# A change to a kernel

A Trainium2 kernel in Tile. Each change is traced through the code before it is run; then its result is given, and at the end why.

## The inputs

From the reference program:

~~~python
kernel_name = 'mk_adaln_ffn_d2_seqx_r4_59dd1c'
~~~

The reference program's inputs, by name, type and shape:

~~~text
x: float32 [8, 256, 512]
itok_Bx257_0_4111: int32 [8, 257]
itok_B_37_3939: int32 [8]
itok_B_0_6: int32 [8]
L0_cond_Wq: float32 [512, 512]
L0_cond_Wk: float32 [256, 512]
L0_cond_Wv: float32 [256, 512]
L0_cond_Wo: float32 [512, 512]
L0_cond_q_norm_scale: float32 [64]
L0_cond_k_norm_scale: float32 [64]
L0_cond_k_blocks: float32 [4112, 4, 16, 64]
L0_cond_v_blocks: float32 [4112, 4, 16, 64]
L0_ffn_gate_w: float32 [8, 512]
L0_ffn_W: float32 [512, 512]
L0_ffn_atoms: float32 [64, 4096]
L0_ffn_expert_atom_weights: float32 [8, 64]
L0_ffn_importance: float32 [8, 4096]
L0_ffn_mask_idx: int32 [4096]
L1_cond_W: float32 [512, 512]
L1_cond_A: float32 [8, 16, 512]
L1_cond_Bm: float32 [8, 512, 16]
L1_cond_scalings: float32 [8]
L1_ffn_gate_w: float32 [512, 8]
L1_ffn_fc1_w: float32 [8, 512, 512]
L1_ffn_fc1_b: float32 [8, 512]
L1_ffn_fc2_w: float32 [8, 512, 512]
L1_ffn_fc2_b: float32 [8, 512]
L1_ffn_alpha: float32 [8]
~~~

## The kernel

This version passes the check below. Parts that the changes do not touch are left out, as marked.

~~~python
from contextlib import ExitStack
import concourse.bass as bass
import concourse.tile as tile
from concourse import mybir
from concourse.masks import make_identity
from concourse._compat import with_exitstack
F32 = mybir.dt.float32
I32 = mybir.dt.int32
F32R = mybir.dt.float32r
BF16 = mybir.dt.bfloat16
AF = mybir.ActivationFunctionType
ALU = mybir.AluOpType
AX = mybir.AxisListType
PSUM = bass.MemoryType.PSUM
DRAM = bass.MemoryType.DRAM
P = 128
B, T, D = 8, 256, 512
N = B * T
NT = N // P
NTB = N // 512
KC = D // P
H, G, HD = 8, 4, 64
HALF = HD // 2
BLOCK, NBLK, NPOOL, WIN = 16, 257, 16 * 257, 256
NCAND = WIN // BLOCK + 1
SCALE = 256.0**-0.5
EPS = 1e-6
E = 8
NS = 4096
NSC = NS // P
ATOMS = 64
NTILE = 39
SKIP = float(1 << 20)
NEG = -1e30
HUGE = 2.0**100
# ... lines 36 to 43 left out
def two_layer_kernel(ctx: ExitStack, tc: tile.TileContext, io: dict, out: list):
    nc = tc.nc
    ctx.enter_context(nc.allow_non_contiguous_dma(reason="small index, scale and bias loads"))
    const = ctx.enter_context(tc.tile_pool(name="const", bufs=1))
    dram = ctx.enter_context(tc.tile_pool(name="dram", bufs=1, space=DRAM))
    kv_new = dram.tile([N, 3 * G * HD], F32, name="kv_new")
    delta_d = dram.tile([D * D + P, E], F32, name="delta_d")
    h_d = dram.tile([N, D], F32, name="h_d")
    g_d = dram.tile([N, D], F32, name="g_d")
    y_d = dram.tile([NTILE * P, D], F32, name="y_d")
    ident = const.tile([P, P], F32, name="ident")
# ... lines 55 to 57 left out
    def constants(tmp):
# ... lines 59 to 89 left out
        for name, sign in (("below", 1), ("above", -1)):
            tri = tmp.tile([P, P], F32, name="tri", tag="tri", bufs=2)
            nc.gpsimd.memset(tri, 1.0)
            nc.gpsimd.affine_select(
# ... lines 94 to 96 left out
                fill=0.0,
# ... lines 98 to 128 left out
    def hot_tile():
        return big.tile([P, 2 * NT, P + 3 * NTILE], BF16, name="hot", tag="big")
    def dispatch(oh, ps, tag, fill=lambda n: None, hot=None, meanwhile=lambda: None):
# ... lines 132 to 147 left out
        for k in range(4):
            src, dst = scan[k % 2], scan[1 - k % 2]
            lo = pad - (1 << k)
# ... lines 151 to 164 left out
        for k in range(3):
            src, dst = ends[k % 2], ends[1 - k % 2]
            lo = 4 - (1 << k)
# ... lines 168 to 172 left out
        slot = route.tile([P, NT, E], F32, name="slot")
        nc.vector.tensor_tensor(
            slot, earlier, base[:, None, :].to_broadcast([P, NT, E]), ALU.add
        )
        own = route.tile([P, 2, NT, E], F32, name="own", tag="own")
        nc.vector.tensor_tensor(
            own, oh, slot[:, None, :, :].to_broadcast([P, 2, NT, E]), ALU.mult
        )
        pos = route.tile([P, 2 * NT], F32, name="pos")
# ... lines 182 to 184 left out
        first = route.tile([P, 2 * NT], F32, name="first")
        nc.vector.tensor_scalar(
            first, pos, P / 2 - 0.5, MAGIC * P, ALU.subtract, ALU.add
        )
        nc.vector.tensor_scalar(first, first, MAGIC * P, None, ALU.subtract)
        first_b = route.tile([P, 2 * NT], BF16, name="first_b")
        nc.vector.tensor_copy(first_b, first)
        q = route.tile([P, 2 * NT], BF16, name="q")
        nc.vector.tensor_tensor(q, pos, first, ALU.subtract)
        fill(3)
# ... lines 195 to 198 left out
        pv = ps.tile([P, 2, NTILE], F32, name="pv", tag=tag)
        CUT = 4
        step = 2 * NT // CUT
        for k in range(CUT):
            ks = slice(k * step, (k + 1) * step)
# ... lines 204 to 210 left out
            nc.vector.tensor_tensor(
# ... lines 212 to 214 left out
                ALU.mult,
            )
            nc.scalar.activation(
                val[:, ks, 1, :], ohj[:, ks, :], AF.Copy, scale=C["row"]
# ... lines 219 to 226 left out
        for k in range(2 * NT):
            if k == NT:
                fill(1)
# ... lines 230 to 236 left out
        tok = route.tile([P, 2, NTILE], F32, name="tok")
        nc.vector.tensor_copy(tok, pv)
        tokf = route.tile([P, NTILE], F32, name="tokf")
        nc.vector.scalar_tensor_tensor(
            tokf, tok[:, 0, :], float(P), tok[:, 1, :], ALU.mult, ALU.add
        )
        src_i = keep.tile([P, NTILE], I32, name="src_i")
        nc.vector.tensor_scalar(src_i, tokf, -float(P), 0.0, ALU.add, ALU.max)
        r["src"] = src_i
        done = route.tile([P, NTILE, E], F32, name="done", tag="own")
        full = [P, NTILE, E]
        nc.vector.tensor_tensor(
            done,
            end[:, None, :].to_broadcast(full),
            C["start"][:, :, None].to_broadcast(full),
            ALU.is_le,
        )
        ef = route.tile([P, NTILE], F32, name="ef")
        nc.vector.tensor_reduce(ef, done, AX.X, ALU.add)
        e_i = keep.tile([P, NTILE], I32, name="e_i")
        nc.vector.tensor_scalar(e_i, ef, float(E - 1), None, ALU.min)
# ... lines 258 to 263 stand in the diff
        (lo_eng or nc.vector).tensor_tensor(lo, src, hi, ALU.subtract)
    def passes(ps, left, right, start=True, stop=True):
        for n, (a, b) in enumerate(((0, 0), (0, 1), (1, 0))):
            last = nc.tensor.matmul(
                ps, left[a], right[b], start=(start and n == 0), stop=(stop and n == 2)
            )
        return last
    def half_tile(pool, tag="big", name="half"):
        return pool.tile([P, 2, KC, D], F32R, name=name, tag=tag)
    def gate_weights(wg, raw, gate_name, pool, ps, tag):
        gw = pool.tile([P, KC, E], F32, name="gw")
        nc.sync.dma_start(gw, io[gate_name].rearrange("(c p) e -> p c e", p=P))
        nc.gpsimd.memset(wg.bitcast(F32), 0.0)
        pw = ps.tile([P, KC, E], F32, name="pw", tag=tag)
        for m in range(KC):
# ... lines 279 to 286 left out
        split((wg[:, :, :E], wg[:, :, E : 2 * E]), pw)
        return gw
    def logits(lg, pg, tb, sb, ps, tag, sbtag):
        g = sb.tile([2 * E, 512], F32, name="g", tag=sbtag)
        nc.vector.tensor_copy(g, pg[: 2 * E, :])
        sum_logits(lg, g, tb, ps, tag)
    def sum_logits(lg, g, tb, ps, tag):
        pl = ps.tile([P, 4, 2 * E], F32, name="pl", tag=tag)
        for t in range(4):
            nc.tensor.transpose(
                pl[:, t, :], g[:, t * P : (t + 1) * P], ident[: 2 * E, : 2 * E]
            )
        nc.vector.tensor_reduce(
            lg[:, 4 * tb : 4 * tb + 4, :],
            pl.rearrange("p t (v e) -> p t e v", v=2),
            AX.X,
            ALU.add,
        )
    big = ctx.enter_context(tc.tile_pool(name="big", bufs=8))
    keep = ctx.enter_context(tc.tile_pool(name="keep", bufs=2))
    with tc.tile_pool(name="tmp", bufs=1) as tmp:
        C = constants(tmp)
    with ExitStack() as att:
        ap = att.enter_context(tc.tile_pool(name="ap", bufs=1))
        wg0 = ap.tile([P, KC, P], F32R, name="wg0")
        NCK = 2 * WIN // P
        NW = 2 * WIN // BLOCK + 1
        NCB = B * NCAND
        kv_i = ap.tile([P, B], I32, name="kv_i")
        nc.sync.dma_start(kv_i, io["kv_lens"].partition_broadcast(P))
        kvf = ap.tile([P, B], F32, name="kvf")
        nc.vector.tensor_copy(kvf, kv_i)
        slot_i = ap.tile([P, B], I32, name="slot_i")
        nc.vector.tensor_scalar(slot_i, kv_i, 4, None, ALU.arith_shift_right)
        nc.vector.tensor_scalar(slot_i, slot_i, NBLK, None, ALU.min)
        xsrc = io["xT"].rearrange("(c p) n -> p c n", p=P)
        QTs = []
        prep = {}
        with ExitStack() as proj:
            dp = proj.enter_context(tc.tile_pool(name="dp", bufs=1))
            dw = proj.enter_context(tc.tile_pool(name="dw", bufs=2))
            xp = proj.enter_context(tc.tile_pool(name="xp", bufs=2))
            idxp = proj.enter_context(tc.tile_pool(name="idxp", bufs=1))
            wp = proj.enter_context(tc.tile_pool(name="wp", bufs=1))
            qp = proj.enter_context(tc.tile_pool(name="qp", bufs=2))
            psd = proj.enter_context(tc.tile_pool(name="psd", bufs=1, space=PSUM))
            pst = proj.enter_context(tc.tile_pool(name="pst", bufs=2, space=PSUM))
            psq = proj.enter_context(tc.tile_pool(name="psq", bufs=2, space=PSUM))
            def load_x(tb):
                x2 = big.tile([P, 2, KC, 512], F32R, name="x2", tag="big")
                for k in range(KC):
                    raw = xp.tile([P, 512], F32, name="xraw", bufs=3)
                    nc.sync.dma_start(raw, xsrc[:, k, tb * 512 : (tb + 1) * 512])
                    split(
# ... lines 341 to 345 left out
            wq = [big.tile([P, KC, 1024], F32R, name=f"wq{a}", tag="big") for a in range(2)]
            wsrc = io["wqkvT"].rearrange("(c p) o -> p c o", p=P)
            x2 = big.tile([P, 2, KC, 512], F32R, name="x2", tag="big")
            stage = [big.tile([P, 8, 512], F32, name="stage", tag="big") for _ in range(2)]
# ... lines 350 to 399 left out
            tab_i = idxp.tile([P, B, NW], I32, name="tab_i")
            for b in range(B):
                v = nc.sync.value_load(slot_i[0:1, b : b + 1], min_val=0, max_val=NBLK)
                nc.sync.dma_start(
                    tab_i[:, b, :],
                    io["table"][b : b + 1, bass.ds(v, NW)]
# ... lines 406 to 410 left out
            part_i = idxp.tile([P, B], I32, name="part_i")
            nc.gpsimd.iota(part_i, pattern=[[0, B]], base=0, channel_multiplier=1)
            low_i = idxp.tile([P, B], I32, name="low_i")
            nc.vector.tensor_scalar(low_i, kv_i, BLOCK - 1, None, ALU.bitwise_and)
# ... lines 415 to 417 left out
            d_i = idxp.tile([P, B], I32, name="d_i")
# ... lines 419 to 421 left out
            nc.vector.tensor_scalar(part_i, part_i, BLOCK - 1, None, ALU.bitwise_and)
            off = idxp.tile([P, B], F32, name="off")
            nc.vector.tensor_copy(off, part_i)
            ND = P // BLOCK + 1
            nd_i = idxp.tile([P, ND], I32, name="nd_i")
# ... lines 427 to 437 left out
            mine = idxp.tile([P, B, NCK, ND], F32, name="mine")
            for c in range(NCK):
                c0 = c * P // BLOCK
                nc.vector.tensor_tensor(
                    mine[:, :, c, :], dth, tab[:, :, c0 : c0 + ND], ALU.mult
                )
            krow = ap.tile([P, B, NCK], F32, name="krow")
            nc.vector.tensor_reduce(krow, mine, AX.X, ALU.add)
            nc.vector.scalar_tensor_tensor(
                krow,
                krow,
                float(BLOCK),
                off[:, :, None].to_broadcast([P, B, NCK]),
                ALU.mult,
                ALU.add,
            )
            j_i = idxp.tile([P, B, NCAND], I32, name="j_i")
            nc.gpsimd.iota(
                j_i, pattern=[[T, B], [BLOCK, NCAND]], base=0, channel_multiplier=0
            )
            cand16 = idxp.tile([P, B, NCAND], F32, name="cand16")
            nc.vector.tensor_scalar(
                cand16, tab[:, :, WIN // BLOCK :], float(BLOCK), None, ALU.mult
# ... lines 461 to 465 left out
            nc.vector.tensor_scalar(clast, cand16, float(BLOCK - 1), None, ALU.add)
            nc.vector.scalar_tensor_tensor(
                clast[:, :, NCAND - 1], low, -1.0, cand16[:, :, NCAND - 1], ALU.add, ALU.add
            )
            FAR = float(1 << 17)
            shift = ap.tile([P, B, NCAND], F32, name="shift")
            nc.vector.tensor_copy(shift, j_i)
            nc.vector.scalar_tensor_tensor(
                shift, shift, FAR, cand16, ALU.add, ALU.subtract
            )
            nc.vector.tensor_tensor(
                shift, shift, low[:, :, None].to_broadcast([P, B, NCAND]), ALU.subtract
            )
            cfirst_r = cfirst.rearrange("p b j -> p (b j)")
            clast_r = clast.rearrange("p b j -> p (b j)")
            shift_r = shift.rearrange("p b j -> p (b j)")
# ... lines 482 to 490 stand in the diff
                    )
# ... lines 492 to 497 stand in the diff
                nc.vector.tensor_scalar(
                    has[:, 0, :], w, 0.5, SKIP, ALU.is_gt, ALU.mult
                )
                nc.vector.tensor_tensor(
                    has[:, 0, :], has[:, 0, :], krow[:, b, :], ALU.add
                )
                nc.vector.tensor_scalar(
                    idx_old[:, b, :], has[:, 0, :], 0.0, None, ALU.max
                )
                nc.vector.tensor_scalar(
                    has[:, 1, :], w, 0.5, SKIP, ALU.is_lt, ALU.mult
                )
                nc.vector.tensor_tensor(w, w, krow[:, b, :], ALU.add)
                nc.vector.tensor_scalar(w, w, -FAR, 0.0, ALU.add, ALU.max)
                nc.vector.tensor_tensor(idx_new[:, b, :], w, has[:, 1, :], ALU.add)
# ... lines 513 to 517 left out
            def delta_base(i):
                k, half = i // 2, (i % 2) * D // 2
                if i == 0:
                    nc.sync.dma_start(w0, io["w0T"].rearrange("(c p) o -> p c o", p=P))
                if half == 0:
                    w0e.append(big.tile([P, D, E], F32, name="w0e", tag="big"))
                for r in range(half, half + D // 2, P):
                    nc.scalar.copy(
# ... lines 526 to 530 left out
            def delta_mix():
                eaw = dp.tile([E, 2, ATOMS], F32, name="eaw")
                nc.sync.dma_start(eaw[:, 0, :], io["eaw"])
                imp = dp.tile([P, NSC, E], F32, name="imp")
                nc.sync.dma_start(imp, io["impT"].rearrange("(k p) e -> p k e", p=P))
# ... lines 536 to 538 left out
                nc.scalar.activation(
                    eaw[:, 0, :], eaw[:, 0, :], AF.Exp, bias=emx, accum_out=esm
                )
                nc.vector.reciprocal(esm, esm)
                nc.vector.tensor_scalar(eaw[:, 0, :], eaw[:, 0, :], esm, None, ALU.mult)
                nc.vector.tensor_copy(eaw[:, 1, :], eaw[:, 0, :])
                pe = psd.tile([P, E], F32, name="pe", tag="pd")
                nc.tensor.transpose(
                    pe, eaw.rearrange("e a k -> e (a k)"), ident[:E, :E]
                )
                mix = dp.tile([P, 2, E], F32R, name="mix")
                split((mix[:, 0, :], mix[:, 1, :]), pe)
                nc.scalar.activation(imp, imp, AF.Exp, scale=-1.0)
# ... lines 552 to 554 left out
            def delta_weights():
                mix, imp = prep["mix"], prep["imp"]
                pw = psd.tile([P, NSC, 2 * E], F32, name="pw", tag="pd")
                raw = big.tile([P, NS], F32, name="atoms_raw", tag="big")
                two = big.tile([P, NS], F32R, name="atoms_two", tag="big")
                for q in range(2):
                    qs = slice(q * NS // 2, (q + 1) * NS // 2)
                    for a in range(2):
                        nc.sync.dma_start(
                            raw[a * ATOMS : (a + 1) * ATOMS, qs], io["atoms"][:, qs]
                        )
                    nc.scalar.copy(two[:, qs], raw[:, qs])
                    nc.gpsimd.tensor_tensor(
                        two[ATOMS:, qs], raw[ATOMS:, qs], two[ATOMS:, qs], ALU.subtract
                    )
                    for k in range(q * NSC // 2, (q + 1) * NSC // 2):
# ... lines 571 to 577 left out
                weighted = dp.tile([P, NSC, E], F32, name="weighted")
# ... lines 579 to 584 left out
                nc.vector.tensor_tensor(weighted, weighted, imp, ALU.mult)
# ... lines 586 to 622 left out
                    same = dw.tile([P, P], BF16, name="same", bufs=3)
# ... lines 624 to 668 left out
            def add_delta(k):
                nc.gpsimd.indirect_dma_start(
                    out=delta_d,
                    out_offset=bass.IndirectOffsetOnAxis(
                        ap=prep["put"][:, k : k + 1], axis=0
                    ),
                    in_=prep["sums"][:, k, :],
                    in_offset=None,
                    bounds_check=D * D + P - 1,
                    compute_op=ALU.add,
                )
            delta_mix()
            NH = H + G
# ... lines 682 to 695 left out
            def project(i, heads, x2):
                h0, h1 = heads
                tb, cols = i // 4, slice((i % 4) * P, (i % 4) * P + P)
# ... lines 699 to 723 left out
                nc.vector.tensor_tensor(
# ... lines 725 to 727 left out
                    ALU.mult,
                )
                gc = gains[tb][:, :, i % 4]
                qb = qp.tile([P, NH, HD], F32, name="qb")
                for n, (lo, hi) in enumerate(((0, H), (H, NH))):
                    if lo < h0 or hi > h1:
                        continue
                    full = [P, hi - lo, HD]
                    nc.gpsimd.tensor_tensor(
                        qb[:, lo:hi, :],
                        qn[:, lo:hi, :],
                        gc[:, 1, n, None, :].to_broadcast(full),
                        ALU.mult,
                    )
                    nc.vector.tensor_tensor(
                        row[:, lo:hi, :],
                        qn[:, lo:hi, :],
                        gc[:, 0, n, None, :].to_broadcast(full),
                        ALU.mult,
                    )
                nc.vector.tensor_tensor(
                    row[:, hs, lo_], row[:, hs, lo_], qb[:, hs, hi_], ALU.subtract
                )
                last = nc.vector.tensor_tensor(
                    row[:, hs, hi_], row[:, hs, hi_], qb[:, hs, lo_], ALU.add
                )
                if h1 == NH:
                    rows_i = kv_new[i * P : (i + 1) * P, :]
                    twice = rows_i[:, : 2 * G * HD].rearrange("p (g v d) -> p g v d", v=2, d=HD)
                    for v in range(2):
                        nc.scalar.dma_start(twice[:, :, v, :], row[:, H:NH, :])
                    nc.scalar.dma_start(
                        rows_i[:, 2 * G * HD :],
                        row[:, NH:, :].rearrange("p h d -> p (h d)"),
                    )
                if h0 > 0:
                    return last
                q2 = qp.tile([P, H, 2, HD], F32R, name="q2")
                split(
# ... lines 767 to 770 left out
                for u in range(2):
# ... lines 772 to 778 left out
                    nc.scalar.copy(QTs[tb][:, 4 * u : 4 * u + 4, cols], pt)
                return last
            with tc.manual_schedule(engines={mybir.EngineType.Pool}):
                for i in range(NT):
                    tb = i // 4
                    if i % 4 == 0:
                        if i > 0:
                            x2 = x_next
                        rotation(tb)
                        QTs.append(big.tile([P, H, 512], F32R, name="QT", tag="big"))
                    last = project(i, (0, NH) if tb < NTB - 1 else (H, NH), x2)
                    with tc.issue_after(last.ins):
                        if i < 2 * KC:
                            delta_base(i)
                        if i == 1:
                            wo_raw = stage[1][:, KC:]
                            nc.sync.dma_start(wo_raw, io["wo"].rearrange("(c p) o -> p c o", p=P))
                            gate_weights(wg0, wo_raw, "gate0T", wp, psd, "pd")
# ... lines 797 to 799 left out
                            delta_places()
                        if i % 4 == 2 and i < NT - 2:
                            x_next = load_x(tb + 1)
                        if 4 <= i < 8:
                            sum_same(i - 4)
                        if i >= 8:
                            add_delta(i - 8)
                        if i == 9 or i == 11:
                            find_rows((i - 9) // 2, idxp, "m")
                for i in range(NT - 4, NT):
                    project(i, (0, H), x2)
        kvp = att.enter_context(tc.tile_pool(name="kvp", bufs=8))
        wop = att.enter_context(tc.tile_pool(name="wop", bufs=1))
        bp = att.enter_context(tc.tile_pool(name="bp", bufs=2))
        sp = att.enter_context(tc.tile_pool(name="sp", bufs=2))
# ... lines 815 to 821 stand in the diff
        nc.gpsimd.affine_select(
            out=band,
            in_=band,
            compare_op=ALU.is_gt,
            fill=NEG,
            base=0,
            pattern=[[1, WU]],
            channel_multiplier=-1,
        )
        nc.gpsimd.affine_select(
            out=band,
            in_=band,
            compare_op=ALU.is_ge,
            fill=NEG,
            base=WIN,
# ... lines 837 to 1029 stand in the diff
        nc.vector.tensor_scalar(co0[:, 0, :], co0[:, 1, :], 1.0, None, ALU.add)
        nc.vector.reciprocal(co0[:, 0, :], co0[:, 0, :])
# ... lines 1032 to 1038 stand in the diff
    held = cs.enter_context(tc.tile_pool(name="held", bufs=1))
    def transposed(src, dst, cols):
        pt = ps_t.tile([P, KC, P], F32, name="pt", tag="pt")
        for k in range(KC):
            nc.tensor.transpose(pt[:, k, :], src[:, k * P : (k + 1) * P], ident)
        split((dst[:, 0, :, cols], dst[:, 1, :, cols]), pt)
    def load_delta(k):
        raw = big2.tile([P, E, D], F32, name="raw", tag="big")
        hi = big.tile([P, E, D], F32R, name="hi", tag="big")
        lo = big.tile([P, E, D], F32R, name="lo", tag="big")
        flat = raw.rearrange("p e r -> p (e r)")
        nc.sync.dma_start(flat, dsrc[k])
        split((hi, lo), flat.rearrange("p (r e) -> p e r", e=E))
        return hi, lo
    PIECE = 2
    def load_raw(src, k, pool, eng):
        raw = pool.tile([P, E, D], F32R, name="raw", tag="big")
        for e in range(0, E, PIECE):
            last = eng.dma_start(raw[:, e : e + PIECE].bitcast(F32), src[k][:, e : e + PIECE])
        return raw, last
    def split_raw(raw, lo_eng=None):
        hi = big.tile([P, E, D], F32R, name="hi", tag="big")
        for e in range(0, E, PIECE):
            es = slice(e, e + PIECE)
            split((hi[:, es], raw[:, es]), raw[:, es].bitcast(F32), lo_eng)
        return hi, raw
    def slot_tile(r, j):
        t = rows.tile([P, D + 8], F32, name="hs", tag="hs", bufs=4)
# ... lines 1067 to 1081 stand in the diff
            hs, at = slot_tile(r, j)
            fetch(j, hs)
            hT = rows.tile([P, 2, KC, P], F32R, name="slotT", bufs=GROUP)
            transposed(hs, hT, slice(0, P))
            v = nc.tensor.value_load(at, min_val=0, max_val=E - 1)
            py = ps_m.tile([P, D], F32, name="py", tag="pm")
            todo.append((j, hT, v, py, at))
        for k in range(KC):
            for j, hT, v, py, at in todo:
                last = passes(
                    py,
                    (hT[:, 0, k, :], hT[:, 1, k, :]),
                    [part[:, bass.ds(v, 1), :] for part in parts[k]],
                    start=(k == 0),
                    stop=(k == KC - 1),
                )
            if after_chunk:
                after_chunk(k)
        for j, hT, v, py, at in todo:
            finish(j, py, at)
        return last
    def condition_weights():
        c = {}
        raw = big2.tile([P, 2 * KC, D], F32, name="w1_raw", tag="big")
        nc.sync.dma_start(raw[:, :KC], io["w1T"].rearrange("(c p) o -> p c o", p=P))
        nc.sync.dma_start(raw[:, KC:], io["w1"].rearrange("(c p) o -> p c o", p=P))
        w1 = half_tile(big2, name="w1")
        split((w1[:, 0], w1[:, 1]), raw[:, :KC])
        c["w1"] = w1
        c["raw"] = raw[:, KC:]
        for name, src in (("b", "b_rows"), ("a", "aT"), ("bT", "bT")):
            t = held.tile([P, D], F32, name=f"{name}_raw")
            c[name] = t
            if name == "bT":
                nc.sync.dma_start(t, io[src])
            else:
                nc.sync.dma_start(
                    t.rearrange("p (c r) -> p c r", c=KC),
                    io[src].rearrange("(c p) r -> p c r", p=P),
                )
        ad_i = held.tile([P, B], I32, name="ad_i")
        nc.sync.dma_start(ad_i, io["adapter_idx"].partition_broadcast(P))
        adf = held.tile([P, B], F32, name="adf")
        nc.vector.tensor_copy(adf, ad_i)
        own_i = held.tile([P, 1], I32, name="own_i")
# ... lines 1127 to 1131 left out
        nc.sync.dma_start(scal, io["scal_rows"])
        use = held.tile([P, B], F32, name="use")
        nc.vector.tensor_scalar(use, adf, own, scal, ALU.is_equal, ALU.mult)
# ... lines 1135 to 1137 left out
        for n in range(2):
            nc.sync.dma_start(out[n][N:, :], zrow[:, n * D // 2 : (n + 1) * D // 2])
        return c
    dsrc = delta_d[: D * D, :].rearrange("(c p r) e -> c p (r e)", p=P, r=D)
    fc = {n: io[f"{n}_w"].rearrange("e (c p) o -> c p e o", p=P) for n in ("fc1", "fc2")}
# ... lines 1143 to 1145 left out
    with ExitStack() as moe:
        GROUP = 4
        rows = moe.enter_context(tc.tile_pool(name="rows0", bufs=3))
        ps_m = moe.enter_context(tc.tile_pool(name="ps_m0", bufs=6, space=PSUM))
        ps_t = moe.enter_context(tc.tile_pool(name="ps_t0", bufs=2, space=PSUM))
        def fetch_h(j, hs):
            gathered(hs, h_d, r0["src"][:, j : j + 1], N - 1)
        def put_y(j, py, at):
            yrow = rows.tile([P, D], F32, name="yrow")
            nc.any.tensor_copy(yrow, py)
            nc.sync.dma_start(y_d[j * P : (j + 1) * P, :], yrow)
        parts = [load_delta(k) for k in range(KC)]
        for n, js in enumerate(groups(GROUP, 0)):
            if n == 8:
                cond = condition_weights()
            last = expert_products(r0, js, fetch_h, parts, put_y)
        with tc.issue_after(last.ins):
# ... lines 1163 to 1177 left out
    route = cs.enter_context(tc.tile_pool(name="route1", bufs=1))
# ... lines 1179 to 1181 left out
    ps_a = cs.enter_context(tc.tile_pool(name="ps_a1", bufs=3, space=PSUM))
# ... lines 1183 to 1187 left out
    lg1 = route.tile([P, NT, E], F32, name="lg")
    x1Ts, xas = [], []
    xa_all = big.tile([P, NTB, 2, 512], F32R, name="xa_all", tag="big")
    pend = {}
    def fetch(i):
        if i % 4 == 0:
            pend["x1T"] = half_tile(big, name="x1T")
            pend["yas"] = big.tile([P, 8, D], F32, name="yas", tag="big")
# ... lines 1196 to 1202 left out
    def combine(i, xt, yas):
# ... lines 1204 to 1214 left out
        cols = slice((i % 4) * P, (i % 4 + 1) * P)
        hi, lo = (x1Ts[i // 4][:, a, :, cols] for a in range(2))
# ... lines 1217 to 1239 left out
    def gate(tb):
        x1T, xa = x1Ts[tb], xas[tb]
        pg = ps_a.tile([P, 512], F32, name="pg", tag="pa")
# ... lines 1243 to 1253 left out
    def condition(i):
        pc = ps_m.tile([P, D], F32, name="pcond", tag="pm")
        x1T, xa = x1Ts[i // 4], xas[i // 4]
        cols = slice((i % 4) * P, (i % 4 + 1) * P)
# ... lines 1258 to 1270 left out
    engines = {
# ... lines 1272 to 1276 left out
    cs.enter_context(tc.manual_schedule(engines=engines))
    if True:
        got = [fetch(i) for i in range(AHEAD)]
        lo = None
        for i in range(NT + 4):
            if i < NT:
                if i + AHEAD < NT:
                    got.append(fetch(i + AHEAD))
                last, lo = lo, combine(i, *got[i])
# ... lines 1286 to 1289 left out
            tb = i // 4 - 1
# ... lines 1291 to 1307 left out
    def take_weights(k):
        raw, _ = load_raw(fc["fc1"], k, big if k else big2, nc.gpsimd if k < 2 else nc.sync)
        hi = big.tile([P, E, D], F32R, name="hi", tag="big")
# ... lines 1311 to 1316 left out
        for _ in range(min(n, len(pieces))):
            split(*pieces.pop(0))
    def fill(n):
        nonlocal filled
        for i in range(filled, filled + n):
            condition(i)
            split_pieces(1)
        filled += n
# ... lines 1325 to 1388 left out
    with ExitStack() as moe:
# ... lines 1390 to 1394 left out
            return big2.tile([P, E, D], F32, name=name, tag="big")
# ... lines 1396 to 1410 left out
        def fetch_g(j, gs):
            last = gathered(gs, g_d, r1["src"][:, j : j + 1], N - 1)
# ... lines 1413 to 1425 left out
        def add_y(j, py, at):
            yw = biased(py, at, b2)
            nc.scalar.activation(yw, yw, AF.Copy, scale=wslot[:, j : j + 1])
            for c in range(2):
                cs = slice(c * D // 2, (c + 1) * D // 2)
                nc.gpsimd.indirect_dma_start(
                    out=out[c],
                    out_offset=bass.IndirectOffsetOnAxis(ap=dst_i[:, j : j + 1], axis=0),
                    in_=yw[:, cs],
                    in_offset=None,
                    bounds_check=N + P - 1,
# ... lines 1437 to 1441 left out
        def next_weights(k):
            parts2.append(split_raw(raws[k]))
            if k + 1 < KC:
                raw, last = load_raw(fc["fc2"], k + 1, big, nc.sync)
# ... lines 1446 to 1485 left out
):
# ... lines 1487 to 1534 left out
    io = {
# ... lines 1536 to 1546 left out
    return np.concatenate(halves, axis=1).reshape(B, T, D)
~~~

## The check

Each version is built for the chip and then run in the instruction-level simulator with its race detector on. The run must end, and the outputs must be finite and agree with the reference within bounds. A version can fail by a data race, a semaphore race, a deadlock, NaN or inf, wrong values, a read of memory that it has not written, or a refusal by the build. The simulator fills memory that was never written with NaN and refuses most reads of bytes that still belong to an earlier tile. Tile gives a tile its slot at its first write; tiles of one tag take their slots in the order in which the code first writes them, while other ready work may be reordered; a deadlock over slots is found when the kernel is built.

## Change 1, to the kernel above

~~~diff
--- before.py
+++ after.py
@@ -258,6 +258,15 @@
         r["expert"] = e_i
         r.update(pos=pos, tok=tok, tokf=tokf, ohq=ohq, ohj=ohj, val=val, hot=hot)
         return r
+    def gathered(t, table, idx, last):
+        return nc.gpsimd.indirect_dma_start(
+            out=t,
+            out_offset=None,
+            in_=table,
+            in_offset=bass.IndirectOffsetOnAxis(ap=idx, axis=0),
+            bounds_check=last,
+            oob_is_err=False,
+        )
     def split(dst, src, lo_eng=None):
         hi, lo = dst
         nc.scalar.copy(hi, src)
@@ -482,9 +491,12 @@
             win = ap.tile([P, B, NCK], F32, name="win")
             idx_old = ap.tile([P, B, NCK], I32, name="idx_old")
             idx_new = ap.tile([P, B, NCK], I32, name="idx_new")
-            def find_rows(b, pool, tag):
-                m = pool.tile([P, NCK, NCB], F32, name="m", tag=tag)
-                for c in range(NCK):
+            found = {}
+            def find_rows(b, pool, tag, part=None):
+                if part in (None, 0):
+                    found[b] = pool.tile([P, NCK, NCB], F32, name="m", tag=tag, bufs=1)
+                m = found[b]
+                for c in range(NCK) if part is None else range(part, min(part + 1, NCK)):
                     row = krow[:, b, c : c + 1]
                     nc.vector.scalar_tensor_tensor(
                         m[:, c, :], clast_r, row, shift_r, ALU.is_ge, ALU.mult
@@ -492,6 +504,8 @@
                     nc.vector.scalar_tensor_tensor(
                         m[:, c, :], cfirst_r, row, m[:, c, :], ALU.is_le, ALU.mult
                     )
+                if part is not None and part < NCK:
+                    return
                 w = win[:, b, :]
                 nc.vector.tensor_reduce(w, m, AX.X, ALU.max)
                 has = ap.tile([P, 2, NCK], F32, name="has", bufs=2)
@@ -815,7 +829,8 @@
         route = att.enter_context(tc.tile_pool(name="route", bufs=1))
         ps_o = att.enter_context(tc.tile_pool(name="ps_o", bufs=3, space=PSUM))
         ps_p = att.enter_context(tc.tile_pool(name="ps_p", bufs=2, space=PSUM))
-        ps_s = att.enter_context(tc.tile_pool(name="ps_s", bufs=3, space=PSUM))
+        ps_s = att.enter_context(tc.tile_pool(name="ps_s", bufs=2, space=PSUM))
+        ps_w = att.enter_context(tc.tile_pool(name="ps_w", bufs=1, space=PSUM))
         WU = 3 * P
         band = wop.tile([P, WU], F32, name="band")
         nc.gpsimd.memset(band, 0.0)
@@ -837,193 +852,250 @@
             pattern=[[-1, WU]],
             channel_multiplier=1,
         )
-        key_i = bp.tile([P, 2 * WIN], I32, name="key_i", tag="outside", bufs=1)
+        key_i = sp.tile([P, 2 * WIN], I32, name="key_i", tag="hrow")
         nc.gpsimd.iota(key_i, pattern=[[1, 2 * WIN]], base=-WIN, channel_multiplier=0)
-        keyf = wop.tile([P, 2 * WIN], F32, name="keyf")
-        nc.vector.tensor_copy(keyf, key_i)
+        keyf = wop.tile([P, 2, 2 * WIN], F32, name="keyf")
         edge = wop.tile([P, 2, B], F32, name="edge")
-        nc.vector.tensor_scalar(edge[:, 0, :], kvf, -HUGE, None, ALU.mult)
-        nc.vector.tensor_scalar(
-            edge[:, 1, :], kvf, float(1 - NBLK * BLOCK), HUGE, ALU.add, ALU.mult
-        )
+        for n, (scale, last) in enumerate(((HUGE, 0.0), (-HUGE, float(1 - NBLK * BLOCK)))):
+            nc.vector.tensor_scalar(keyf[:, n, :], key_i, scale, None, ALU.mult)
+            nc.vector.tensor_scalar(edge[:, n, :], kvf, last, scale, ALU.add, ALU.mult)
         woT_raw = big.tile([P, KC, D], F32, name="woT_raw", tag="big")
         nc.sync.dma_start(woT_raw, io["woT"].rearrange("(c p) o -> p c o", p=P))
         woT = half_tile(big, name="woT")
-        split((woT[:, 0], woT[:, 1]), woT_raw)
-        def gather(b):
-            kvs = []
-            for c in range(NCK):
-                kv = kvp.tile([P, 3 * G * HD], F32, name="kv")
-                for table, idx, last in (
-                    (io["cache"], idx_old, NPOOL * BLOCK - 1),
-                    (kv_new, idx_new, N - 1),
-                ):
-                    nc.gpsimd.indirect_dma_start(
-                        out=kv,
-                        out_offset=None,
-                        in_=table,
-                        in_offset=bass.IndirectOffsetOnAxis(
-                            ap=idx[:, b, c : c + 1], axis=0
-                        ),
-                        bounds_check=last,
-                        oob_is_err=False,
+        att.enter_context(
+            tc.manual_schedule(
+                engines={
+                    mybir.EngineType.PE,
+                    mybir.EngineType.DVE,
+                    mybir.EngineType.Activation,
+                    mybir.EngineType.Pool,
+                }
+            )
+        )
+        steps = [(b, t, u) for b in range(B) for t in range(T // P) for u in range(2)]
+        NH4 = 4 * len(steps)
+        LAG = 4
+        kv_of, ks_of, mask_of, e_of, pT_of, po_of = {}, {}, {}, {}, {}, {}
+        oTs = []
+        lg0 = route.tile([P, NT, E], F32, name="lg")
+        def gather(b, chunks, new):
+            for c in chunks:
+                if not new:
+                    kv_of.setdefault(b, []).append(kvp.tile([P, 3 * G * HD], F32, name="kv"))
+                if new:
+                    gathered(kv_of[b][c], kv_new, idx_new[:, b, c : c + 1], N - 1)
+                else:
+                    gathered(
+                        kv_of[b][c], io["cache"], idx_old[:, b, c : c + 1], NPOOL * BLOCK - 1
                     )
-                kvs.append(kv)
-            return kvs
-        def key_stack(kvs):
-            KS = big.tile([P, 2, G, 2 * WIN], F32R, name="KS", tag="big")
-            for c in range(NCK):
-                pk = ps_o.tile([P, G, P], F32, name="pk", tag="ps_o")
-                for g in range(G):
-                    nc.tensor.transpose(pk[:, g, :], kvs[c][:, g * P : (g + 1) * P], ident)
-                split([KS[:, a, :, c * P : (c + 1) * P] for a in range(2)], pk)
-            return KS
+        slot_work = {}
+        now = 0
+        def later(n, f):
+            slot_work.setdefault(now + n, []).append(f)
+        def split_later(dst, src):
+            hi, lo = dst
+            later(1, lambda: nc.scalar.copy(hi, src))
+            later(2, lambda: nc.vector.tensor_tensor(lo, src, hi, ALU.subtract))
+        def key_stack(b, c):
+            if c == 0:
+                ks_of[b] = big.tile([P, 2, G, 2 * WIN], F32R, name="KS", tag="big")
+            pk = ps_o.tile([P, G, P], F32, name="pk", tag="ps_o")
+            for g in range(G):
+                nc.tensor.transpose(pk[:, g, :], kv_of[b][c][:, g * P : (g + 1) * P], ident)
+            split_later([ks_of[b][:, a, :, c * P : (c + 1) * P] for a in range(2)], pk)
         def masks(b):
-            mask = bp.tile([P, T // P, WU], F32, name="mask")
-            for n, s in enumerate((-HUGE, HUGE)):
-                outside = bp.tile([P, 2 * WIN], F32, name="outside", bufs=1)
-                nc.scalar.activation(
-                    outside, keyf, AF.Relu, bias=edge[:, n, b : b + 1], scale=s
-                )
-                for t in range(T // P):
-                    nc.gpsimd.tensor_tensor(
-                        mask[:, t, :],
-                        mask[:, t, :] if n else band,
-                        outside[:, t * P : t * P + WU],
-                        ALU.subtract,
-                    )
-            return mask
-        def scores(b, t, u, KS, mask):
+            mask_of[b] = bp.tile([P, T // P, WU], F32, name="mask")
+            near = bp.tile([P, 2 * WIN], F32, name="near", bufs=1)
+            nc.vector.tensor_scalar(
+                near, keyf[:, 0, :], edge[:, 0, b : b + 1], 0.0, ALU.add, ALU.min
+            )
+            nc.vector.scalar_tensor_tensor(
+                near, keyf[:, 1, :], edge[:, 1, b : b + 1], near, ALU.add, ALU.min
+            )
+            for t in range(T // P):
+                nc.gpsimd.tensor_tensor(
+                    mask_of[b][:, t, :], band, near[:, t * P : t * P + WU], ALU.add
+                )
+        def scores(s):
+            n, h = divmod(s, 4)
+            b, t, u = steps[n]
+            e = e_of[s] = sp.tile([P, WU], F32, name="e", bufs=LAG + 1)
+            mn = sp.tile([P, 1], F32, name="mn", bufs=LAG + 1)
+            sm = sp.tile([P, 1], F32, name="sm", bufs=LAG + 1)
             cols = slice((b % 2) * T + t * P, (b % 2) * T + (t + 1) * P)
-            e = sp.tile([P, 4, WU], F32, name="e")
-            mn = sp.tile([P, 4], F32, name="mn", bufs=3)
-            sm = sp.tile([P, 4], F32, name="sm", bufs=3)
-            for h in range(4):
-                ps = ps_s.tile([P, WU], F32, name="ps")
-                for a in range(2):
-                    nc.tensor.matmul(
-                        ps,
-                        QTs[b // 2][:, 4 * u + h, cols],
-                        KS[:, a, 2 * u + h // 2, t * P : t * P + WU],
-                        start=(a == 0),
-                        stop=(a == 1),
-                    )
-                nc.vector.tensor_tensor_reduce(
-                    e[:, h, :],
+            ps = ps_s.tile([P, WU], F32, name="ps")
+            for a in range(2):
+                nc.tensor.matmul(
                     ps,
-                    mask[:, t, :],
+                    QTs[b // 2][:, 4 * u + h, cols],
+                    ks_of[b][:, a, 2 * u + h // 2, t * P : t * P + WU],
+                    start=(a == 0),
+                    stop=(a == 1),
+                )
+            later(
+                1,
+                lambda: nc.vector.tensor_tensor_reduce(
+                    e,
+                    ps,
+                    mask_of[b][:, t, :],
                     -SCALE,
                     -NEG,
                     ALU.add,
                     ALU.min,
-                    mn[:, h : h + 1],
-                )
-                nc.scalar.activation(
-                    e[:, h, :],
-                    e[:, h, :],
+                    mn,
+                ),
+            )
+            later(
+                2,
+                lambda: nc.scalar.activation(
+                    e,
+                    e,
                     AF.Exp,
-                    bias=mn[:, h : h + 1],
+                    bias=mn,
                     scale=-1.0,
-                    accum_out=sm[:, h : h + 1],
-                )
+                    accum_out=sm,
+                ),
+            )
+            later(3, lambda: shares(e, sm))
+        def shares(e, sm):
             nc.vector.reciprocal(sm, sm)
-            for h in range(4):
-                nc.vector.tensor_scalar(
-                    e[:, h, :], e[:, h, :], sm[:, h : h + 1], None, ALU.mult
-                )
-            return e
-        def values(b, t, u, e, kvs, oTh):
-            pT = sp.tile([P, 2, 3, 2, P], F32, name="pT")
-            for h in range(4):
-                pp = ps_p.tile([P, 3, P], F32, name="pp")
-                for c in range(3):
-                    nc.tensor.transpose(
-                        pp[:, c, :], e[:, h, c * P : (c + 1) * P], ident
-                    )
-                nc.scalar.copy(pT[:, h // 2, :, h % 2, :], pp)
+            nc.vector.tensor_scalar(e, e, sm, None, ALU.mult)
+        def turned(s):
+            n, h = divmod(s, 4)
+            if h == 0:
+                pT_of[n] = sp.tile([P, 2, 3, 2, P], F32, name="pT")
+            pp = ps_p.tile([P, 3, P], F32, name="pp")
+            for c in range(3):
+                nc.tensor.transpose(pp[:, c, :], e_of[s][:, c * P : (c + 1) * P], ident)
+            e_of.pop(s)
+            later(1, lambda: nc.scalar.copy(pT_of[n][:, h // 2, :, h % 2, :], pp))
+        def values(n):
+            b, t, u = steps[n]
+            if n % 8 == 0:
+                oTs.append(half_tile(big, name="oTh"))
             po = ps_o.tile([P, 2 * P], F32, name="po", tag="ps_o")
             for c in range(3):
                 for r in range(2):
                     v0 = 2 * G * HD + (2 * u + r) * HD
                     nc.tensor.matmul(
                         po[r * HD : (r + 1) * HD, :],
-                        kvs[t + c][:, v0 : v0 + HD],
-                        pT[:, r, c].rearrange("p h q -> p (h q)"),
+                        kv_of[b][t + c][:, v0 : v0 + HD],
+                        pT_of[n][:, r, c].rearrange("p h q -> p (h q)"),
                         start=(c == 0),
                         stop=(c == 2),
                     )
             cols = slice((b % 2) * T + t * P, (b % 2) * T + (t + 1) * P)
-            split(
-                [oTh[:, a, 2 * u : 2 * u + 2, cols] for a in range(2)],
+            split_later(
+                [oTs[-1][:, a, 2 * u : 2 * u + 2, cols] for a in range(2)],
                 po.rearrange("p (h q) -> p h q", h=2),
             )
-        lg0 = route.tile([P, NT, E], F32, name="lg")
-        def out_block(tb, oTh, logit):
-            if logit:
-                pg = ps_o.tile([P, 512], F32, name="pg", tag="ps_o")
-                for k in range(KC):
-                    for a in range(2):
-                        nc.tensor.matmul(
-                            pg,
-                            wg0[:, k, :],
-                            oTh[:, a, k, :],
-                            start=(k + a == 0),
-                            stop=(k + a == KC),
-                        )
-                logits(lg0, pg, tb, sp, ps_o, "ps_o", "hrow")
-            else:
-                for t in range(4):
-                    ph = ps_o.tile([P, D], F32, name="ph", tag="ps_o")
-                    cols = slice(t * P, (t + 1) * P)
-                    for k in range(KC):
-                        passes(
-                            ph,
-                            (oTh[:, 0, k, cols], oTh[:, 1, k, cols]),
-                            (woT[:, 0, k, :], woT[:, 1, k, :]),
-                            start=(k == 0),
-                            stop=(k == KC - 1),
-                        )
-                    hrow = sp.tile([P, D], F32, name="hrow", tag="hrow")
-                    nc.any.tensor_copy(hrow, ph)
-                    nc.sync.dma_start(
-                        h_d[tb * 512 + t * P : tb * 512 + (t + 1) * P, :], hrow
+        def gate_block(tb):
+            pg = ps_o.tile([P, 512], F32, name="pg", tag="ps_o")
+            for k in range(KC):
+                for a in range(2):
+                    nc.tensor.matmul(
+                        pg,
+                        wg0[:, k, :],
+                        oTs[tb][:, a, k, :],
+                        start=(k + a == 0),
+                        stop=(k + a == KC),
                     )
-        steps = [(b, t, u) for b in range(B) for t in range(T // P) for u in range(2)]
-        kv_of, ks_of, mask_of, e_of = {}, {}, {}, {}
-        oTs = []
-        def prepare(b):
-            ks_of[b] = key_stack(kv_of[b])
-            mask_of[b] = masks(b)
-        def begin(n):
-            b, t, u = steps[n]
-            part = n % 4
-            if n == 0:
-                kv_of[0] = gather(0)
-                prepare(0)
-            if part == 0 and b + 1 < B:
-                kv_of[b + 1] = gather(b + 1)
-            if part == 1 and b + 2 < B:
-                find_rows(b + 2, sp, "hrow")
-            if part == 2 and b + 1 < B:
-                prepare(b + 1)
-            if 8 + n < NSC:
-                add_delta(8 + n)
-            e_of[n] = scores(b, t, u, ks_of[b], mask_of[b])
-        with tc.manual_schedule(engines={mybir.EngineType.Pool}):
-            begin(0)
-            for n, (b, t, u) in enumerate(steps):
-                if n + 1 < len(steps):
-                    begin(n + 1)
-                if b % 2 == 0 and t == 0 and u == 0:
-                    oTs.append(half_tile(big, name="oTh"))
-                values(b, t, u, e_of.pop(n), kv_of[b], oTs[-1])
-                if b % 2 == 1 and t == 1 and u == 1:
-                    out_block(b // 2, oTs[-1], True)
-                    if b // 2 > 0:
-                        out_block(b // 2 - 1, oTs[-2], False)
+            g = sp.tile([2 * E, 512], F32, name="g", tag="hrow")
+            later(1, lambda: nc.scalar.copy(g, pg[: 2 * E, :]))
+            return g
+        wo_done = 0
+        wo_ps = {}
+        def put_row(ph, i):
+            hrow = sp.tile([P, D], F32, name="hrow", tag="hrow")
+            nc.scalar.copy(hrow, ph)
+            nc.sync.dma_start(h_d[i * P : (i + 1) * P, :], hrow)
+        def wo_parts(n):
+            nonlocal wo_done
+            for m in range(wo_done, wo_done + n):
+                i, k = divmod(m, KC)
+                oT = oTs[i // 4]
+                cols = slice((i % 4) * P, (i % 4 + 1) * P)
+                if k == 0:
+                    wo_ps[i] = ps_w.tile([P, D], F32, name="ph")
+                passes(
+                    wo_ps[i],
+                    (oT[:, 0, k, cols], oT[:, 1, k, cols]),
+                    (woT[:, 0, k, :], woT[:, 1, k, :]),
+                    start=(k == 0),
+                    stop=(k == KC - 1),
+                )
+                if k == KC - 1:
+                    later(1, lambda i=i: put_row(wo_ps.pop(i), i))
+            wo_done += n
+        def between(b, i):
+            nb = b + 1
+            if i in GATHER_AT and 0 < b and nb < B:
+                for chunks, new in GATHER_AT[i]:
+                    gather(nb, chunks, new)
+            if i == 8 and nb < B:
+                masks(nb)
+            if i in STACK_AT and nb < B:
+                key_stack(nb, STACK_AT[i])
+            if i in FIND_AT and b + 2 < B:
+                find_rows(b + 2, sp, "found", FIND_AT[i])
+            if i in (5, 9, 13):
+                add_delta(8 + 3 * b + i // 4 - 1)
+            tb = b // 2 - 1
+            if tb >= 0:
+                if b % 2 == 0:
+                    if i == 9:
+                        pend["g"] = gate_block(tb)
+                    if i == 14:
+                        sum_logits(lg0, pend["g"], tb, ps_o, "ps_o")
+                if tb < 2 and (i % 2 == 0 or i == 15) and wo_done < 4 * KC * (tb + 1):
+                    wo_parts(1)
+        GATHER_AT = {1: [([0], False)], 6: [([1, 2, 3], False), (range(NCK), True)]}
+        FIND_AT = {2: 0, 3: 1, 5: 2, 7: 3, 9: 4}
+        STACK_AT = {10: 0, 12: 1, 13: 2, 15: 3}
+        pend = {}
+        def slot(n):
+            nonlocal now
+            now = n
+            for f in slot_work.pop(n, []):
+                f()
+        gather(0, range(NCK), False)
+        gather(0, range(NCK), True)
+        masks(0)
+        split((woT[:, 0], woT[:, 1]), woT_raw)
+        for c in range(NCK):
+            key_stack(0, c)
+            slot(now + 1)
+        gather(1, range(NCK), False)
+        gather(1, range(NCK), True)
+        slot(now + 1)
+        first = now + 1
+        for s in range(NH4 + LAG + 6):
+            slot(first + s)
+            if s < NH4:
+                scores(s)
+            t = s - LAG
+            if 0 <= t < NH4:
+                turned(t)
+            if t >= 5 and (t - 5) % 4 == 0 and (t - 5) // 4 < len(steps):
+                values((t - 5) // 4)
+            if s < NH4:
+                between(*divmod(s, 16))
+        slot(now + 1)
+        slot(now + 1)
+        pend["g"] = gate_block(NTB - 1)
+        slot(now + 1)
+        wo_parts(KC)
+        slot(now + 1)
+        sum_logits(lg0, pend["g"], NTB - 1, ps_o, "ps_o")
+        assert not slot_work
+        def fill(n):
+            for _ in range(n):
+                wo_parts(KC)
+                slot(now + 1)
         nc.vector.tensor_scalar(lg0, lg0, 50.0, -50.0, ALU.min, ALU.max)
         oh0, top0 = top2(lg0, "0")
-        r0 = dispatch(oh0, ps_o, "ps_o")
+        fill(1)
+        r0 = dispatch(oh0, ps_o, "ps_o", fill)
         co0 = keep.tile([P, 2, NT], F32, name="co0")
         nc.vector.tensor_tensor(co0[:, 1, :], top0[:, 1, :], top0[:, 0, :], ALU.subtract)
         nc.scalar.activation(co0[:, 1, :], co0[:, 1, :], AF.Exp)
@@ -1032,7 +1104,7 @@
         nc.vector.tensor_tensor(co0[:, 1, :], co0[:, 1, :], co0[:, 0, :], ALU.mult)
         pos0_i = keep.tile([P, 2 * NT], I32, name="pos0_i")
         nc.vector.tensor_copy(pos0_i, r0["pos"])
-        out_block(NTB - 1, oTs[-1], False)
+        fill(NT - wo_done // KC)
     big2 = ctx.enter_context(tc.tile_pool(name="big2", bufs=2))
     slots = ctx.enter_context(tc.tile_pool(name="slots", bufs=1))
     cs = ctx.enter_context(ExitStack())
@@ -1067,15 +1139,6 @@
         at = t[0:1, D : D + 1].bitcast(I32)
         nc.gpsimd.tensor_copy(at, r["expert"][0:1, j : j + 1])
         return t[:, :D], at
-    def gathered(t, table, idx, last):
-        return nc.gpsimd.indirect_dma_start(
-            out=t,
-            out_offset=None,
-            in_=table,
-            in_offset=bass.IndirectOffsetOnAxis(ap=idx, axis=0),
-            bounds_check=last,
-            oob_is_err=False,
-        )
     def expert_products(r, js, fetch, parts, finish, after_chunk=None):
         todo = []
         for j in js:
~~~

### Trace

1. The hunks in order.
   - `gathered` moves above `split`, body unchanged.
   - `find_rows` gains `part` and the `found` dict, with `bufs=1`.
   - `ps_s` goes from 3 to 2 buffers and `ps_w` is added with 1.
   - `key_i` moves to `sp`, tag "hrow". `keyf` becomes `[P, 2, 512]`, and `edge` is rebuilt.
   - The attention loop becomes a slot-driven pipeline with `later`, `slot`, `turned`, `values`, `wo_parts` and `between`, under a manual schedule of PE, DVE, Activation and Pool.
   - `dispatch` receives `fill`, and the tail calls `fill(NT - wo_done // KC)`.
   - The old `gathered` is removed.

2. Is the mask still the same? The old code subtracted relu(-H(key+kv)) and then relu(H(key+kv+1-4112)). The new one adds min(H·key+H·kv, 0), then takes the minimum with -H·key-H·(kv+1-4112). The two limits never both apply to one key, so the minimum equals the sum. H is 2^100 and the integers stay below 2^13, so the products are exact and finite. `near` is both input and output of one instruction, at the same elements. `key_i` is int32 read by VectorE, and small integers convert exactly. The Pool add has only SBUF operands, `band` and `near`.

3. Do the `find_rows` parts cover everything? NCK = 4. Parts 0 to 3 do one chunk each. Part 4 gives `range(4, 4)`, which is empty, and skips the return because `part < NCK` is false, so the tail runs. `FIND_AT` is 2, 3, 5, 7, 9, and part 0 creates the tile. Rows for b+2 are made in batch b. The gather for b+2 comes in batch b+1 at i=1 and i=6, after them. Batches 0 and 1 are found in the projection loop at i=9 and i=11.

4. Do the deferred lambdas bind the right values? Those in `scores`, `turned` and `split_later` capture names local to one call. The one inside the `wo_parts` loop uses `i=i`. The startup loop runs slots 1 to 4, slot 5 follows the gather of batch 1, and `first` is 6. Every later slot number is consecutive, so no work is skipped. `values(31)` falls at s=133, and the loop runs to s=137. The final gate copy and `put_row` each get a following slot, so `assert not slot_work` holds.

5. Is each head's data ready? For head s, the reduce is at slot s+1, Exp at s+2 and shares at s+3; `turned` reads at s+4, after them. The copy to `pT` for head 4n+3 is in slot s=4n+8, and `values(n)` comes at s=4n+9. `e` has 5 buffers: e(s+5) is first written at slot s+6, after its reader at s+4. `pT` has 2, and pT(n+1) starts at s=4n+8, after `values(n-1)` at s=4n+5.

6. Could a score read keys that are not split yet? `STACK_AT` places chunks at i=10, 12, 13 and 15. The low part of chunk 2 is emitted at slot i=15. Chunk 3 gets hi in the next batch's slot 0 and lo in slot 1. Scores with t=0 read columns 0 to 383, chunks 0 to 2. Chunk 3 is read from i=8. For batch 0, the last low part is in slot 5, before the loop.

7. Can `kvp` with 8 buffers jam the Pool queue? Batches 0 and 1 fill all 8. Chunk 0 of batch 2 is gathered at s=17. Chunk 0 of batch 0 was last read by `values(1)` at s=13. Chunks 1 to 3 are gathered at s=22, after `values(3)` at s=21. Their releases precede them in issue, and nothing those readers need stands behind the gather on Pool. The cache gather precedes the `kv_new` gather on each tile, and Tile orders the overlap.

8. PSUM banks: 3 + 2 + 2 + 1 = 8. For `ps_o` the worst batch is even, b≥2. At i=9 `po` and `pg` are taken, at i=10 `pk`. `po` is released at slot 11, `pg` read at slot 10. At i=13 live are pk(12), po(13), pk(13). Slot 14 releases pk(12) before `pl` is taken at i=14. Slot 15 releases the other two. `ps_s` with 2 works because ps(s) is read at slot s+1. In `ps_w`, `put_row` runs in the slot after the fourth part, before the next `k == 0`, also for i=14 followed by 15. Its accumulation stays open across other matmuls, but those use other banks; the Trainium skill's PSUM page says first_mm clears only the written bank's bits.

9. Does the tag "big" with 8 slots deadlock? At s=42 and 43 live are QT1, QT2, QT3, woT, KS2, oTh0, oTh1 and KS3, which is 8. QT0 and KS1 ended at s=31. oTh0 ends at batch 3, i=12 (s=60). oTh2 is first written about s=74, with QT2, QT3, woT, KS4, oTh1 live and KS5 joining: 7. At s=10 there are four QT, woT, KS0, oTh0 and KS1, with `woT_raw` already split: again 8. Where `prep["sums"]` lives is left out; the peak demand the printed code makes is not above the old four QT, woT, two KS and oTh.

10. Does output projection read finished columns? Parts run at even i and 15, nine per batch, from b=2. m=12 (row block 3) comes in batch 3, i=6, s=54; its data is split by slot 39. Row block 7 uses `values(15)` at s=69 and is read in batch 5. The loop stops at 32. Then 4 make 36, `fill(1)` 40, and, counting the printed fills alone, `fill(3)` 52, the dispatch's `fill(1)` 56, and the last call is at most 16-14 = 2 blocks, to 64. Fills on left-out lines cannot be counted, but the last call takes whatever remains.

11. Gate logits: `gate_block(0)` at s=41 reads oTh0 after its last split at slot 39. `g` shares "hrow" with 2 buffers. It is first written at slot i=10 and read at i=14; hrow tiles come at slots 7 and 15. At the end, `g` and one hrow occupy the two. The last `gate_block(NTB - 1)` follows two flush slots.

12. `add_delta` index 8+3b+i//4-1 gives 8, 9, 10 for b=0 and 29, 30, 31 for b=7, exactly the old set 8 to 31.

13. Space: keyf adds 2048 B. `e` goes from 12288 to 7680. "found" adds 2176, while hrow drops from 4352 to 4096. The sum is slightly negative before the small `mn` and `sm` tiles. `mask` at i=8 reuses the slot of batch nb-2, whose last reduce is at slot 0 of batch b.

14. Are the operands legal and the names bound? ScalarE and VectorE read PSUM, Pool touches none. `wo_done` and `now` are bound in the enclosing function before the nonlocals run. `GATHER_AT` and `pend` are bound before `between` is called, and the later redefinition of `fill` comes after the last call to this one.

15. Weighing: no fault was found. The riskiest new access is the PE's in-order reading of chunk 3 of KS right after a batch boundary, closed by `t * P : t * P + WU` reaching it only from i=8. The next is the full `big` pool at s=42, closed by releases already issued. The remaining risk is in the left-out dispatch lines under the wider manual schedule. The forecast is a pass.

Verdict before the run: it passes the check (chance of passing: 84 in 100).

### Result

The version passed the check.

## Why change 1 passed

A near version deadlocked:

~~~text
DeadlockException: Deadlock detected!
Tile kv_3228 (needed by I-3231, InstDMACopy from kernel.py::262) is waiting for a slot of tag 'kv' (without tag= or offset=, a tile's tag is its name) of pool 'kvp' (bufs=8); all of that tag's slots are held by kv_2422, kv_2426, kv_2430, kv_2696, kv_2802, kv_2806, kv_2810, kv_3119.
Tile pl_3038 (needed by I-3039, InstMatmult from kernel.py::305) is waiting for a slot of tag 'ps_o' of pool 'ps_o' (bufs=3); all of that tag's slots are held by ph_2872, pk_3012, po_3005.
If the tiles on a line above must be live at the same time, raise bufs= for their tag or give some of them another tag.
[cut]
~~~

From that version to this one:

~~~diff
--- before.py
+++ after.py
@@ -830,5 +830,6 @@
         ps_o = att.enter_context(tc.tile_pool(name="ps_o", bufs=3, space=PSUM))
         ps_p = att.enter_context(tc.tile_pool(name="ps_p", bufs=2, space=PSUM))
-        ps_s = att.enter_context(tc.tile_pool(name="ps_s", bufs=3, space=PSUM))
+        ps_s = att.enter_context(tc.tile_pool(name="ps_s", bufs=2, space=PSUM))
+        ps_w = att.enter_context(tc.tile_pool(name="ps_w", bufs=1, space=PSUM))
         WU = 3 * P
         band = wop.tile([P, WU], F32, name="band")
@@ -1016,5 +1017,5 @@
                 cols = slice((i % 4) * P, (i % 4 + 1) * P)
                 if k == 0:
-                    wo_ps[i] = ps_o.tile([P, D], F32, name="ph", tag="ps_o")
+                    wo_ps[i] = ps_w.tile([P, D], F32, name="ph")
                 passes(
                     wo_ps[i],
~~~

The tightest place is PSUM tag "ps_o", with three buffers, at `i == 14` of an even batch from b=2. `sum_logits` then takes `pl`. The `po` and `pk` written at i=13 are still live, because `split_later` emits their last read, the VectorE subtract, in slot 15. The `pk` of i=12 was released in slot 14, so exactly one buffer is free.

What keeps it free is `wo_ps[i] = ps_w.tile([P, D], F32, name="ph")`. The near version took `ph` from "ps_o". In b=2 the second `ph` opens at i=8. Its fourth part at i=14 is issued after `sum_logits`, and its `put_row` copy comes in slot 15.

The message shows this state: `pl_3038` waits while `ph_2872`, `pk_3012` and `po_3005` hold all three. The manual schedule keeps PE and DVE in code order, so the remaining `passes` stand behind the `pl` transposes and the two subtracts behind the `pl` reduce. No holder can be released. `kv_3228` likely waits downstream, since the stopped PE never finishes reading the older kv tiles.

The deciding rule comes from the message and the code: a tile waits for a slot of its tag. Dropping `ps_s` to two pays for `ps_w`: 3+2+2+1 = 8 banks. Each score tile is read one slot after it is written.

On a chip. No chip run of this version is shown, and a pass in the simulator leaves that open.

The trace in hindsight. The forecast was right. Step 8 decided it: it counted pk(12), po(13), pk(13) at i=13, the release before `pl`, and the separate `ps_w`. It did not say that an open `ph` in "ps_o" would have been the fatal fourth tile.

Step 10 is false in "nine per batch": the bound `wo_done < 4 * KC * (tb + 1)` gives 9, 7, 9, 7 parts in batches 2 to 5, which makes the 32 it goes on to use.

Step 9 left open where `prep["sums"]` lives, and step 10 the fills on left-out lines. The pass settles both for the build and the simulator, along with the left-out dispatch lines that step 15 doubted. Step 7 asserted the Pool order without listing the queue.

To carry over. When a pipelined rewrite under a manual schedule defers a tile's last read to a later slot, count every live tile of each PSUM tag at each new allocation, including an accumulator held open over several slots. Then check whether each holder's release, or work that it depends on, is issued after the waiting tile's work on the same engine.
